# A change to a kernel

A Trainium2 kernel in Tile. Each change is traced through the code before it is run; then its result is given, and at the end why.

## The inputs

The reference program's inputs, by name, type and shape:

~~~text
r_user_embedding: float32 [1024, 128]
r_item_historical_embedding: float32 [1024, 100, 128]
r_item_embedding: float32 [1024, 128]
r_mask: int32 [1024, 100]
r_sequential_length: int32 [1024]
L0_rec_gru_Wih: float32 [384, 128]
L0_rec_gru_Whh: float32 [384, 128]
L0_rec_gru_bih: float32 [384]
L0_rec_gru_bhh: float32 [384]
L0_rec_att_W0: float32 [80, 512]
L0_rec_att_b0: float32 [80]
L0_rec_att_W1: float32 [40, 80]
L0_rec_att_b1: float32 [40]
L0_rec_att_W2: float32 [1, 40]
L0_rec_att_b2: float32 [1]
L0_rec_aug_Wr: float32 [128, 256]
L0_rec_aug_br: float32 [128]
L0_rec_aug_Wu: float32 [128, 256]
L0_rec_aug_bu: float32 [128]
L0_rec_aug_Wh: float32 [128, 256]
L0_rec_aug_bh: float32 [128]
L0_rec_ph_W0: float32 [200, 640]
L0_rec_ph_b0: float32 [200]
L0_rec_ph_W1: float32 [80, 200]
L0_rec_ph_b1: float32 [80]
L0_rec_ph_W2: float32 [1, 80]
L0_rec_ph_b2: float32 [1]
~~~

## The kernel

This version passes the check below.

~~~python
from contextlib import ExitStack
import concourse.bass as bass
import concourse.tile as tile
from concourse import mybir
from concourse.bass import ts
from concourse.masks import make_identity
from concourse._compat import with_exitstack
F32 = mybir.dt.float32
I32 = mybir.dt.int32
AF = mybir.ActivationFunctionType
ALU = mybir.AluOpType
AX = mybir.AxisListType
PSUM = bass.MemoryType.PSUM
DRAM = bass.MemoryType.DRAM
P = 128
B = 1024
T = 100
HB = 512
NH = B // HB
NG = B // P
A0, A1 = 80, 40
M0, M1 = 200, 80
MC = 100
RES = 16
@with_exitstack
def kernel_body(ctx: ExitStack, tc: tile.TileContext, a: dict, out: bass.AP):
    nc = tc.nc
    const = ctx.enter_context(tc.tile_pool(name="const", bufs=1))
    dram = ctx.enter_context(tc.tile_pool(name="dram", bufs=1, space=DRAM))
    resp = ctx.enter_context(tc.tile_pool(name="resp", bufs=1))
    keys_d = dram.tile([T - RES, P, B], F32, name="keys_d")
    mask_d = dram.tile([T, B], F32, name="mask_d")
    e_d = dram.tile([T, B], F32, name="e_d")
    att_d = dram.tile([T, B], F32, name="att_d")
    res = resp.tile([P, RES, B], F32, name="res")
    def load(name, shape, src=None, dt=F32):
        t = const.tile(shape, dt, name=name)
        nc.sync.dma_start(out=t, in_=a[name] if src is None else src)
        return t
    mask_ti = load("mask_ti", [T, B], dt=I32)
    wih = load("wih", [P, 3, P])
    whh = load("whh", [P, 3, P])
    bih = load("bih", [P, 3])
    bhh = load("bhh", [P, 3])
    item = load("item", [P, B])
    w0 = load("w0", [P, 4, A0])
    b0 = load("b0", [A0, 1])
    w1 = load("w1", [A0, A1])
    b1 = load("b1", [A1, 1])
    b2 = load("b2", [T, 1], a["b2"].partition_broadcast(T))
    w2 = const.tile([A1, 2 * T - 1], F32, name="w2")
    nc.vector.memset(w2, 0.0)
    nc.sync.dma_start(out=w2[:, T - 1 : T], in_=a["w2"])
    mask_tf = const.tile([T, B], F32, name="mask_tf")
    nc.vector.tensor_copy(mask_tf, mask_ti)
    nc.sync.dma_start(out=mask_d, in_=mask_tf)
    ident = const.tile([P, P], F32, name="ident")
    make_identity(nc, ident)
    ones = const.tile([T, P], F32, name="ones")
    nc.vector.memset(ones, 1.0)
    step_i = const.tile([P, 1], I32, name="step_i")
    nc.gpsimd.iota(step_i, pattern=[[0, 1]], base=0, channel_multiplier=1)
    step = const.tile([P, 1], F32, name="step")
    nc.vector.tensor_copy(step, step_i)
    brz = const.tile([P, 2], F32, name="brz")
    nc.vector.tensor_add(brz, bih[:, 0:2], bhh[:, 0:2])
    wk = const.tile([P, A0], F32, name="wk")
    nc.vector.tensor_add(wk, w0[:, 0, :], w0[:, 2, :])
    wq = const.tile([P, A0], F32, name="wq")
    nc.vector.tensor_sub(wq, w0[:, 1, :], w0[:, 2, :])
    hist = const.tile([P, B], F32, name="hist")
    nc.gpsimd.memset(hist, 0.0)
    h0 = const.tile([P, B], F32, name="h0")
    nc.vector.memset(h0, 0.0)
    q0 = const.tile([A0, B], F32, name="q0")
    s_t = const.tile([T, B], F32, name="s_t")
    with tc.tile_pool(name="xp", bufs=3) as xp, tc.tile_pool(
        name="hp", bufs=3
    ) as hp, tc.tile_pool(name="wp", bufs=2) as wp, tc.tile_pool(
        name="ps_s", bufs=1, space=PSUM
    ) as ps_s, tc.tile_pool(name="ps_g", bufs=4, space=PSUM) as ps_g, tc.tile_pool(
        name="ps_a", bufs=2, space=PSUM
    ) as ps_a:
        for i in range(NH):
            pq = ps_a.tile([A0, HB], F32, tag="a", name="pq")
            nc.tensor.matmul(pq, lhsT=wq, rhs=item[:, ts(i, HB)], start=True, stop=True)
            nc.scalar.activation(q0[:, ts(i, HB)], pq, AF.Identity, bias=b0)
        sc = [ps_s.tile([T, HB], F32, tag=f"sc{i}", name=f"sc{i}") for i in range(NH)]
        def gru(x, h, hn, cols):
            def gate(g, parts):
                ps = ps_g.tile([P, HB], F32, tag="g", name=f"ps{g}")
                for n, (w, v) in enumerate(parts):
                    nc.tensor.matmul(
                        ps,
                        lhsT=w[:, g, :],
                        rhs=v[:, cols],
                        start=(n == 0),
                        stop=(n == len(parts) - 1),
                    )
                return ps
            pr = gate(0, ((wih, x), (whh, h)))
            r = wp.tile([P, HB], F32, name="r")
            nc.scalar.activation(r, pr, AF.Sigmoid, bias=brz[:, 0:1])
            ph = gate(2, ((whh, h),))
            pi = gate(2, ((wih, x),))
            pz = gate(1, ((wih, x), (whh, h)))
            z = wp.tile([P, HB], F32, name="z")
            nc.scalar.activation(z, pz, AF.Sigmoid, bias=brz[:, 1:2])
            u = wp.tile([P, HB], F32, name="u")
            nc.vector.scalar_tensor_tensor(
                out=u, in0=ph, scalar=bhh[:, 2:3], in1=r, op0=ALU.add, op1=ALU.mult
            )
            nc.vector.tensor_add(u, pi, u)
            n = wp.tile([P, HB], F32, name="n")
            nc.scalar.activation(n, u, AF.Tanh, bias=bih[:, 2:3])
            d = wp.tile([P, HB], F32, name="d")
            nc.vector.tensor_sub(d, h[:, cols], n)
            nc.vector.tensor_mul(d, z, d)
            nc.vector.tensor_add(hn[:, cols], n, d)
        def score(t, k, i):
            cols = ts(i, HB)
            kq = wp.tile([P, HB], F32, name="kq")
            nc.vector.tensor_mul(kq, k[:, cols], item[:, cols])
            p0 = ps_a.tile([A0, HB], F32, tag="a", name="p0")
            nc.tensor.matmul(p0, lhsT=wk, rhs=k[:, cols], start=True, stop=False)
            nc.tensor.matmul(p0, lhsT=w0[:, 3, :], rhs=kq, start=False, stop=True)
            f0 = wp.tile([A0, HB], F32, name="f0")
            nc.vector.tensor_add(f0, p0, q0[:, cols])
            nc.scalar.activation(f0, f0, AF.Relu)
            p1 = ps_a.tile([A1, HB], F32, tag="a", name="p1")
            nc.tensor.matmul(p1, lhsT=w1, rhs=f0, start=True, stop=True)
            f1 = wp.tile([A1, HB], F32, name="f1")
            nc.scalar.activation(f1, p1, AF.Relu, bias=b1)
            nc.tensor.matmul(
                sc[i],
                lhsT=w2[:, T - 1 - t : 2 * T - 1 - t],
                rhs=f1,
                start=(t == 0),
                stop=(t == T - 1),
            )
        h = h0
        for t in range(T):
            x = xp.tile([P, B], F32, name="x")
            nc.sync.dma_start(out=x, in_=a["hist_x"][t])
            m = xp.tile([P, B], F32, name="m")
            nc.sync.dma_start(out=m, in_=mask_d[t].partition_broadcast(P))
            if t < T - RES:
                hn = hp.tile([P, B], F32, name="hn")
            else:
                hn = res[:, t - (T - RES), :]
            for i in range(NH):
                gru(x, h, hn, ts(i, HB))
            nc.gpsimd.tensor_mul(m, x, m)
            nc.gpsimd.tensor_add(hist, hist, m)
            for i in range(NH):
                score(t, hn, i)
            if t < T - RES:
                nc.sync.dma_start(out=keys_d[t], in_=hn)
            h = hn
        for i in range(NH):
            nc.scalar.activation(s_t[:, ts(i, HB)], sc[i], AF.Relu, bias=b2)
    wr = load("wr", [P, 2, P])
    wu = load("wu", [P, 2, P])
    wh = load("wh", [P, 2, P])
    br = load("br", [P, 1])
    bu = load("bu", [P, 1])
    bh = load("bh", [P, 1])
    user = load("user", [P, B])
    m0 = load("m0", [P, 5, M0])
    c0 = load("c0", [MC, M0 // MC])
    m1 = load("m1", [MC, M0 // MC, M1])
    c1 = load("c1", [M1, 1])
    m2 = load("m2", [M1, 1])
    c2 = load("c2", [1, 1])
    len_i = load("len_i", [P, B], a["len_i"].partition_broadcast(P), dt=I32)
    length = const.tile([P, B], F32, name="length")
    nc.vector.tensor_copy(length, len_i)
    with tc.tile_pool(name="sp", bufs=1) as sp, tc.tile_pool(
        name="kp", bufs=4
    ) as kp, tc.tile_pool(name="ps_t", bufs=2, space=PSUM) as ps_t, tc.tile_pool(
        name="ps_p", bufs=1, space=PSUM
    ) as ps_p:
        mask_i = sp.tile([P, NG, T], I32, name="mask_i")
        nc.sync.dma_start(out=mask_i, in_=a["mask"].rearrange("(g p) t -> p g t", p=P))
        on = sp.tile([P, NG, T], F32, name="on")
        nc.vector.tensor_scalar(on, mask_i, 1.0, None, ALU.is_equal)
        e = sp.tile([P, NG, T], F32, name="e")
        for g in range(0, NG, 4):
            pt = ps_t.tile([P, 4, P], F32, tag="t", name="pt")
            for j in range(4):
                nc.tensor.transpose(pt[:, j, :T], s_t[:, ts(g + j, P)], ident[:T, :T])
            nc.vector.tensor_mul(e[:, g : g + 4, :], pt[:, :, :T], on[:, g : g + 4, :])
        top = sp.tile([P, NG], F32, name="top")
        nc.vector.tensor_reduce(top, e, AX.X, ALU.max)
        nc.vector.tensor_sub(e, e, top.unsqueeze(2).to_broadcast([P, NG, T]))
        nc.scalar.activation(e, e, AF.Exp)
        nc.vector.tensor_mul(e, e, on)
        e_t = sp.tile([T, B], F32, name="e_t")
        for g in range(0, NG, 4):
            pe = ps_t.tile([T, 4, P], F32, tag="t", name="pe")
            for j in range(4):
                nc.tensor.transpose(pe[:, j, :], e[:, g + j, :], ident)
            nc.vector.tensor_copy(
                e_t[:, g * P : (g + 4) * P], pe.rearrange("t j p -> t (j p)")
            )
        nc.sync.dma_start(out=e_d, in_=e_t)
        rsum = sp.tile([P, B], F32, name="rsum")
        for i in range(NH):
            pl = ps_t.tile([P, HB], F32, tag="t", name="pl")
            nc.tensor.matmul(pl, lhsT=ones, rhs=e_t[:, ts(i, HB)], start=True, stop=True)
            nc.vector.reciprocal(rsum[:, ts(i, HB)], pl)
        pool = [ps_p.tile([P, HB], F32, tag=f"p{i}", name=f"pool{i}") for i in range(NH)]
        order = list(range(T - RES, T)) + list(range(T - RES))
        for n, t in enumerate(order):
            eb = kp.tile([P, B], F32, name="eb")
            nc.sync.dma_start(out=eb, in_=e_d[t].partition_broadcast(P))
            if t < T - RES:
                k = kp.tile([P, B], F32, name="k")
                nc.sync.dma_start(out=k, in_=keys_d[t])
            else:
                k = res[:, t - (T - RES), :]
            nc.vector.tensor_mul(eb, k, eb)
            for i in range(NH):
                nc.tensor.matmul(
                    pool[i],
                    lhsT=ident,
                    rhs=eb[:, ts(i, HB)],
                    start=(n == 0),
                    stop=(n == T - 1),
                )
        att = sp.tile([T, B], F32, name="att")
        for i in range(NH):
            cols = ts(i, HB)
            nc.vector.tensor_mul(att[:, cols], pool[i][:T, :], rsum[:T, cols])
        nc.vector.scalar_tensor_tensor(
            out=att,
            in0=length[:T, :],
            scalar=step[:T, :],
            in1=att,
            op0=ALU.is_gt,
            op1=ALU.mult,
        )
        nc.sync.dma_start(out=att_d, in_=att)
    with tc.tile_pool(name="kp3", bufs=3) as kp, tc.tile_pool(
        name="hp3", bufs=3
    ) as hp, tc.tile_pool(name="wp3", bufs=2) as wp, tc.tile_pool(
        name="ps3", bufs=8, space=PSUM
    ) as ps3:
        def augru(k, at, h, hn, cols):
            pr = ps3.tile([P, HB], F32, tag="g", name="pr")
            nc.tensor.matmul(pr, lhsT=wr[:, 1, :], rhs=k[:, cols], start=True, stop=False)
            nc.tensor.matmul(pr, lhsT=wr[:, 0, :], rhs=h[:, cols], start=False, stop=True)
            r = wp.tile([P, HB], F32, name="r")
            nc.scalar.activation(r, pr, AF.Sigmoid, bias=br)
            nc.vector.tensor_mul(r, h[:, cols], r)
            pu = ps3.tile([P, HB], F32, tag="g", name="pu")
            nc.tensor.matmul(pu, lhsT=wu[:, 1, :], rhs=k[:, cols], start=True, stop=False)
            nc.tensor.matmul(pu, lhsT=wu[:, 0, :], rhs=h[:, cols], start=False, stop=True)
            u = wp.tile([P, HB], F32, name="u")
            nc.scalar.activation(u, pu, AF.Sigmoid, bias=bu)
            nc.gpsimd.tensor_mul(u, u, at[:, cols])
            ph = ps3.tile([P, HB], F32, tag="g", name="ph")
            nc.tensor.matmul(ph, lhsT=wh[:, 1, :], rhs=k[:, cols], start=True, stop=False)
            nc.tensor.matmul(ph, lhsT=wh[:, 0, :], rhs=r, start=False, stop=True)
            d = wp.tile([P, HB], F32, name="d")
            nc.scalar.activation(d, ph, AF.Tanh, bias=bh)
            nc.vector.tensor_sub(d, d, h[:, cols])
            nc.vector.tensor_mul(d, u, d)
            nc.vector.tensor_add(hn[:, cols], h[:, cols], d)
        h = h0
        for t in range(T):
            at = kp.tile([P, B], F32, name="at")
            nc.sync.dma_start(out=at, in_=att_d[t].partition_broadcast(P))
            if t < T - RES:
                k = kp.tile([P, B], F32, name="k3")
                nc.sync.dma_start(out=k, in_=keys_d[t])
            else:
                k = res[:, t - (T - RES), :]
            if t < T - 1:
                hn = hp.tile([P, B], F32, name="hn3")
            else:
                hn = const.tile([P, B], F32, name="last")
            for i in range(NH):
                augru(k, at, h, hn, ts(i, HB))
            h = hn
    with tc.tile_pool(name="fp", bufs=1) as fp, tc.tile_pool(
        name="ps4", bufs=2, space=PSUM
    ) as ps4:
        rlen = fp.tile([P, B], F32, name="rlen")
        nc.vector.reciprocal(rlen, length)
        nc.vector.tensor_mul(hist, hist, rlen)
        cross = fp.tile([P, B], F32, name="cross")
        nc.vector.tensor_mul(cross, item, hist)
        comb = (user, item, hist, cross, h)
        y = fp.tile([1, B], F32, name="y")
        for i in range(NH):
            cols = ts(i, HB)
            f0 = fp.tile([MC, M0 // MC, HB], F32, name="g0", bufs=2)
            for j in range(M0 // MC):
                p0 = ps4.tile([MC, HB], F32, tag="p0", name="p0")
                for c, v in enumerate(comb):
                    nc.tensor.matmul(
                        p0,
                        lhsT=m0[:, c, ts(j, MC)],
                        rhs=v[:, cols],
                        start=(c == 0),
                        stop=(c == len(comb) - 1),
                    )
                nc.scalar.activation(f0[:, j, :], p0, AF.Sigmoid, bias=c0[:, j : j + 1])
            p1 = ps4.tile([M1, HB], F32, tag="p1", name="p1")
            for j in range(M0 // MC):
                nc.tensor.matmul(
                    p1,
                    lhsT=m1[:, j, :],
                    rhs=f0[:, j, :],
                    start=(j == 0),
                    stop=(j == M0 // MC - 1),
                )
            f1 = fp.tile([M1, HB], F32, name="g1", bufs=2)
            nc.scalar.activation(f1, p1, AF.Sigmoid, bias=c1)
            p2 = ps4.tile([1, HB], F32, tag="p2", name="p2")
            nc.tensor.matmul(p2, lhsT=m2, rhs=f1, start=True, stop=True)
            nc.scalar.activation(y[:, cols], p2, AF.Sigmoid, bias=c2)
        nc.sync.dma_start(out=out.rearrange("(o b) -> o b", o=1), in_=y)
def _laid_out(np, r):
    def blocks(w, k):
        return w.reshape(w.shape[0], k, -1).transpose(2, 1, 0)
    def gates(w):
        return w.reshape(3, P, P).transpose(2, 0, 1)
    w = {k[len("L0_rec_") :]: v for k, v in r.items() if k.startswith("L0_rec_")}
    d = {
        "hist_x": r["r_item_historical_embedding"].transpose(1, 2, 0),
        "user": r["r_user_embedding"].T,
        "item": r["r_item_embedding"].T,
        "mask": r["r_mask"],
        "mask_ti": r["r_mask"].T,
        "len_i": r["r_sequential_length"],
        "wih": gates(w["gru_Wih"]),
        "whh": gates(w["gru_Whh"]),
        "bih": w["gru_bih"].reshape(3, P).T,
        "bhh": w["gru_bhh"].reshape(3, P).T,
        "w0": blocks(w["att_W0"], 4),
        "b0": w["att_b0"].reshape(A0, 1),
        "w1": w["att_W1"].T,
        "b1": w["att_b1"].reshape(A1, 1),
        "w2": w["att_W2"].T,
        "b2": w["att_b2"],
        "wr": blocks(w["aug_Wr"], 2),
        "wu": blocks(w["aug_Wu"], 2),
        "wh": blocks(w["aug_Wh"], 2),
        "br": w["aug_br"].reshape(P, 1),
        "bu": w["aug_bu"].reshape(P, 1),
        "bh": w["aug_bh"].reshape(P, 1),
        "m0": blocks(w["ph_W0"], 5),
        "c0": w["ph_b0"].reshape(M0 // MC, MC).T,
        "m1": blocks(w["ph_W1"], M0 // MC),
        "c1": w["ph_b1"].reshape(M1, 1),
        "m2": w["ph_W2"].T,
        "c2": w["ph_b2"].reshape(1, 1),
    }
    return {k: np.ascontiguousarray(v) for k, v in d.items()}
def kernel(**inputs):
    import numpy as _np
    import concourse.bacc as _bacc
    import concourse.tile as _tile
    from concourse import mybir as _mybir
    from concourse.bass_utils import run_bass_kernel_spmd as _run
    nc = _bacc.Bacc("TRN2", target_bir_lowering=False, num_devices=1)
    arrays, args = {}, {}
    laid = _laid_out(_np, {k: _np.asarray(v) for k, v in inputs.items()})
    for name, v in laid.items():
        arrays[f"in_{name}"] = v
        args[name] = nc.dram_tensor(
            f"in_{name}", v.shape, _mybir.dt.from_np(v.dtype), kind="ExternalInput"
        ).ap()
    out = nc.dram_tensor("out_0", (B,), F32, kind="ExternalOutput").ap()
    with _tile.TileContext(nc) as tc:
        kernel_body(tc, args, out)
    r = _run(nc, [arrays], core_ids=[0])
    return r.results[0]["out_0"]
~~~

## The check

Each version is built for the chip and then run in the instruction-level simulator with its race detector on. The run must end, and the outputs must be finite and agree with the reference within bounds. A version can fail by a data race, a semaphore race, a deadlock, NaN or inf, wrong values, a read of memory that it has not written, or a refusal by the build. The simulator fills memory that was never written with NaN and refuses most reads of bytes that still belong to an earlier tile. Tile gives a tile its slot at its first write; tiles of one tag take their slots in the order in which the code first writes them, while other ready work may be reordered; a deadlock over slots is found when the kernel is built. The race detector takes semaphore waits and drains, with what follows from them, as order. Queue order serves between TensorE's matmuls and transposes, except in the row-tile case below; on another engine it does not order a compute instruction's write after an earlier compute instruction's read, whatever the distance. It also counts as data races, when nothing orders them, two engines on one PSUM bank and 32-partition quadrant, reads included; two matmuls from different row tiles of one tiling mode into one bank and quadrant; and two Pool instructions in which different Q7 cores both read or both write the same 16 partitions, the cores being counted from each operand's start partition. A wait on an engine's compute instruction covers its earlier compute instructions. Most reads of SBUF or PSUM bytes last written under another tensor's name are refused, padding included.

## Change 1, to the kernel above

~~~diff
--- before.py
+++ after.py
@@ -18,296 +18,335 @@
 HB = 512
 NH = B // HB
 NG = B // P
+GH = HB // P
 A0, A1 = 80, 40
 M0, M1 = 200, 80
 MC = 100
-RES = 16
+F1 = slice(0, A1)
+F0 = (slice(A1, 96), slice(97, 121))
+W0 = (slice(0, 96 - A1), slice(96 - A1, A0))
+SC = 96
+ENDS = (48, 92, T)
+LAG = 5
+GAP = 4
 @with_exitstack
 def kernel_body(ctx: ExitStack, tc: tile.TileContext, a: dict, out: bass.AP):
     nc = tc.nc
     const = ctx.enter_context(tc.tile_pool(name="const", bufs=1))
     dram = ctx.enter_context(tc.tile_pool(name="dram", bufs=1, space=DRAM))
-    resp = ctx.enter_context(tc.tile_pool(name="resp", bufs=1))
-    keys_d = dram.tile([T - RES, P, B], F32, name="keys_d")
+    keys_d = dram.tile([T, P, B], F32, name="keys_d")
     mask_d = dram.tile([T, B], F32, name="mask_d")
-    e_d = dram.tile([T, B], F32, name="e_d")
+    e_d = [dram.tile([P, B], F32, name=f"e_d{j}") for j in range(len(ENDS))]
     att_d = dram.tile([T, B], F32, name="att_d")
-    res = resp.tile([P, RES, B], F32, name="res")
     def load(name, shape, src=None, dt=F32):
         t = const.tile(shape, dt, name=name)
         nc.sync.dma_start(out=t, in_=a[name] if src is None else src)
         return t
-    mask_ti = load("mask_ti", [T, B], dt=I32)
     wih = load("wih", [P, 3, P])
     whh = load("whh", [P, 3, P])
     bih = load("bih", [P, 3])
     bhh = load("bhh", [P, 3])
+    pre = ctx.enter_context(tc.tile_pool(name="pre", bufs=1))
+    mask_ti = pre.tile([T, B], I32, name="mask_ti", tag="once")
+    nc.sync.dma_start(out=mask_ti, in_=a["mask_ti"])
     item = load("item", [P, B])
     w0 = load("w0", [P, 4, A0])
-    b0 = load("b0", [A0, 1])
-    w1 = load("w1", [A0, A1])
-    b1 = load("b1", [A1, 1])
-    b2 = load("b2", [T, 1], a["b2"].partition_broadcast(T))
-    w2 = const.tile([A1, 2 * T - 1], F32, name="w2")
-    nc.vector.memset(w2, 0.0)
-    nc.sync.dma_start(out=w2[:, T - 1 : T], in_=a["w2"])
-    mask_tf = const.tile([T, B], F32, name="mask_tf")
+    mask_tf = pre.tile([T, B], F32, name="mask_tf", tag="once2")
     nc.vector.tensor_copy(mask_tf, mask_ti)
     nc.sync.dma_start(out=mask_d, in_=mask_tf)
     ident = const.tile([P, P], F32, name="ident")
     make_identity(nc, ident)
-    ones = const.tile([T, P], F32, name="ones")
-    nc.vector.memset(ones, 1.0)
     step_i = const.tile([P, 1], I32, name="step_i")
     nc.gpsimd.iota(step_i, pattern=[[0, 1]], base=0, channel_multiplier=1)
     step = const.tile([P, 1], F32, name="step")
     nc.vector.tensor_copy(step, step_i)
     brz = const.tile([P, 2], F32, name="brz")
     nc.vector.tensor_add(brz, bih[:, 0:2], bhh[:, 0:2])
-    wk = const.tile([P, A0], F32, name="wk")
-    nc.vector.tensor_add(wk, w0[:, 0, :], w0[:, 2, :])
-    wq = const.tile([P, A0], F32, name="wq")
-    nc.vector.tensor_sub(wq, w0[:, 1, :], w0[:, 2, :])
+    wk = const.tile([P, P], F32, name="wk")
+    wkq = const.tile([P, P], F32, name="wkq")
+    wq = const.tile([P, P], F32, name="wq")
+    w12 = const.tile([P, P], F32, name="w12")
+    bm = const.tile([P, 1], F32, name="bm")
+    for w in (wk, wkq, wq, w12, bm):
+        nc.gpsimd.memset(w, 0.0)
+    for f, s in zip(F0, W0):
+        nc.vector.tensor_add(wk[:, f], w0[:, 0, s], w0[:, 2, s])
+        nc.vector.tensor_copy(wkq[:, f], w0[:, 3, s])
+        nc.vector.tensor_sub(wq[:, f], w0[:, 1, s], w0[:, 2, s])
+        nc.sync.dma_start(out=w12[f, F1], in_=a["w1"][s, :])
+        nc.sync.dma_start(out=bm[f, :], in_=a["b0"][s, :])
+    nc.sync.dma_start(out=w12[F1, SC : SC + 1], in_=a["w2"])
+    nc.sync.dma_start(out=bm[F1, :], in_=a["b1"])
+    nc.sync.dma_start(out=bm[SC : SC + 1, :], in_=a["b2"].partition_broadcast(1))
     hist = const.tile([P, B], F32, name="hist")
     nc.gpsimd.memset(hist, 0.0)
-    h0 = const.tile([P, B], F32, name="h0")
+    h0 = const.tile([P, HB], F32, name="h0")
     nc.vector.memset(h0, 0.0)
-    q0 = const.tile([A0, B], F32, name="q0")
-    s_t = const.tile([T, B], F32, name="s_t")
-    with tc.tile_pool(name="xp", bufs=3) as xp, tc.tile_pool(
-        name="hp", bufs=3
-    ) as hp, tc.tile_pool(name="wp", bufs=2) as wp, tc.tile_pool(
-        name="ps_s", bufs=1, space=PSUM
-    ) as ps_s, tc.tile_pool(name="ps_g", bufs=4, space=PSUM) as ps_g, tc.tile_pool(
-        name="ps_a", bufs=2, space=PSUM
-    ) as ps_a:
-        for i in range(NH):
-            pq = ps_a.tile([A0, HB], F32, tag="a", name="pq")
-            nc.tensor.matmul(pq, lhsT=wq, rhs=item[:, ts(i, HB)], start=True, stop=True)
-            nc.scalar.activation(q0[:, ts(i, HB)], pq, AF.Identity, bias=b0)
-        sc = [ps_s.tile([T, HB], F32, tag=f"sc{i}", name=f"sc{i}") for i in range(NH)]
-        def gru(x, h, hn, cols):
+    q0 = const.tile([P, B], F32, name="q0")
+    pooled = const.tile([P, B], F32, name="pooled")
+    y = const.tile([1, B], F32, name="y")
+    xp = ctx.enter_context(tc.tile_pool(name="xp", bufs=5))
+    hp = ctx.enter_context(tc.tile_pool(name="hp", bufs=8))
+    wp = ctx.enter_context(tc.tile_pool(name="wp", bufs=3))
+    sp = ctx.enter_context(tc.tile_pool(name="sp", bufs=2))
+    kp = ctx.enter_context(tc.tile_pool(name="kp", bufs=4))
+    ps = ctx.enter_context(tc.tile_pool(name="ps", bufs=6, space=PSUM))
+    pa = ctx.enter_context(tc.tile_pool(name="pa", bufs=2, space=PSUM))
+    for i in range(NH):
+        pq = pa.tile([P, HB], F32, tag="a", name="pq")
+        nc.tensor.matmul(pq, lhsT=wq, rhs=item[:, ts(i, HB)], start=True, stop=True)
+        nc.scalar.activation(q0[:, ts(i, HB)], pq, AF.Identity, bias=bm)
+    later = {}
+    def load_later():
+        mask_i = pre.tile([P, NG, T], I32, name="mask_i", tag="once")
+        nc.sync.dma_start(out=mask_i, in_=a["mask"].rearrange("(g p) t -> p g t", p=P))
+        on = const.tile([P, NG, T], F32, name="on")
+        nc.vector.tensor_scalar(on, mask_i, 1.0, None, ALU.is_equal)
+        later["on"] = on
+        for n, shape in (
+            ("wr", [P, 2, P]),
+            ("wu", [P, 2, P]),
+            ("wh", [P, 2, P]),
+            ("br", [P, 1]),
+            ("bu", [P, 1]),
+            ("bh", [P, 1]),
+            ("user", [P, B]),
+            ("m0", [P, 5, M0]),
+            ("c0", [MC, M0 // MC]),
+            ("m1", [MC, M0 // MC, M1]),
+            ("c1", [M1, 1]),
+            ("m2", [M1, 1]),
+            ("c2", [1, 1]),
+        ):
+            later[n] = load(n, shape)
+        len_i = pre.tile([P, B], I32, name="len_i", tag="once2")
+        nc.sync.dma_start(out=len_i, in_=a["len_i"].partition_broadcast(P))
+        length = const.tile([P, B], F32, name="length")
+        nc.vector.tensor_copy(length, len_i)
+        later["length"] = length
+    class Half:
+        def __init__(self, i):
+            self.i = i
+            self.cols = ts(i, HB)
+            self.h = None
+            self.mv = None
+            self.block = 0
+            self.s_b = None
+            self.todo = []
+        def gru(self, t):
+            cols = self.cols
+            x = xp.tile([P, HB], F32, name="x")
+            nc.sync.dma_start(out=x, in_=a["hist_x"][t][:, cols])
+            m = xp.tile([P, HB], F32, name="m")
+            nc.sync.dma_start(out=m, in_=mask_d[t, cols].partition_broadcast(P))
+            h = self.h
+            hn = hp.tile([P, HB], F32, tag="h", name="hn")
             def gate(g, parts):
-                ps = ps_g.tile([P, HB], F32, tag="g", name=f"ps{g}")
+                p = ps.tile([P, HB], F32, tag="g", name=f"ps{g}")
                 for n, (w, v) in enumerate(parts):
                     nc.tensor.matmul(
-                        ps,
+                        p,
                         lhsT=w[:, g, :],
-                        rhs=v[:, cols],
+                        rhs=v,
                         start=(n == 0),
                         stop=(n == len(parts) - 1),
                     )
-                return ps
-            pr = gate(0, ((wih, x), (whh, h)))
+                return p
+            both = ((wih, x), (whh, h)) if t else ((wih, x),)
+            pr = gate(0, both)
             r = wp.tile([P, HB], F32, name="r")
             nc.scalar.activation(r, pr, AF.Sigmoid, bias=brz[:, 0:1])
-            ph = gate(2, ((whh, h),))
+            if t:
+                ph = gate(2, ((whh, h),))
             pi = gate(2, ((wih, x),))
-            pz = gate(1, ((wih, x), (whh, h)))
+            pz = gate(1, both)
             z = wp.tile([P, HB], F32, name="z")
             nc.scalar.activation(z, pz, AF.Sigmoid, bias=brz[:, 1:2])
             u = wp.tile([P, HB], F32, name="u")
-            nc.vector.scalar_tensor_tensor(
-                out=u, in0=ph, scalar=bhh[:, 2:3], in1=r, op0=ALU.add, op1=ALU.mult
-            )
+            if t:
+                nc.vector.scalar_tensor_tensor(
+                    out=u, in0=ph, scalar=bhh[:, 2:3], in1=r, op0=ALU.add, op1=ALU.mult
+                )
+            else:
+                nc.vector.tensor_scalar_mul(u, r, bhh[:, 2:3])
             nc.vector.tensor_add(u, pi, u)
             n = wp.tile([P, HB], F32, name="n")
             nc.scalar.activation(n, u, AF.Tanh, bias=bih[:, 2:3])
             d = wp.tile([P, HB], F32, name="d")
-            nc.vector.tensor_sub(d, h[:, cols], n)
+            nc.vector.tensor_sub(d, h if t else h0, n)
             nc.vector.tensor_mul(d, z, d)
-            nc.vector.tensor_add(hn[:, cols], n, d)
-        def score(t, k, i):
-            cols = ts(i, HB)
-            kq = wp.tile([P, HB], F32, name="kq")
-            nc.vector.tensor_mul(kq, k[:, cols], item[:, cols])
-            p0 = ps_a.tile([A0, HB], F32, tag="a", name="p0")
-            nc.tensor.matmul(p0, lhsT=wk, rhs=k[:, cols], start=True, stop=False)
-            nc.tensor.matmul(p0, lhsT=w0[:, 3, :], rhs=kq, start=False, stop=True)
-            f0 = wp.tile([A0, HB], F32, name="f0")
-            nc.vector.tensor_add(f0, p0, q0[:, cols])
-            nc.scalar.activation(f0, f0, AF.Relu)
-            p1 = ps_a.tile([A1, HB], F32, tag="a", name="p1")
-            nc.tensor.matmul(p1, lhsT=w1, rhs=f0, start=True, stop=True)
-            f1 = wp.tile([A1, HB], F32, name="f1")
-            nc.scalar.activation(f1, p1, AF.Relu, bias=b1)
-            nc.tensor.matmul(
-                sc[i],
-                lhsT=w2[:, T - 1 - t : 2 * T - 1 - t],
-                rhs=f1,
-                start=(t == 0),
-                stop=(t == T - 1),
+            nc.vector.tensor_add(hn, n, d)
+            nc.gpsimd.tensor_mul(m, x, m)
+            nc.gpsimd.tensor_add(hist[:, cols], hist[:, cols], m)
+            nc.sync.dma_start(out=keys_d[t][:, cols], in_=hn)
+            self.h = hn
+        def attend(self, t):
+            parts = []
+            if t < T:
+                kq = wp.tile([P, HB], F32, name="kq")
+                nc.vector.tensor_mul(kq, self.h, item[:, self.cols])
+                parts += [(wk, self.h), (wkq, kq)]
+            if self.mv is not None:
+                parts += [(w12, self.mv)]
+            p = pa.tile([P, HB], F32, tag="a", name="pm")
+            for n, (w, v) in enumerate(parts):
+                nc.tensor.matmul(
+                    p, lhsT=w, rhs=v, start=(n == 0), stop=(n == len(parts) - 1)
+                )
+            f = wp.tile([P, HB], F32, name="f")
+            nc.vector.tensor_add(f, p, q0[:, self.cols])
+            mv = wp.tile([P, HB], F32, name="mv", bufs=4)
+            nc.scalar.activation(mv, f, AF.Relu)
+            self.mv = mv
+            s = t - 2
+            if s < 0:
+                return
+            a0 = ENDS[self.block - 1] if self.block else 0
+            if s == a0:
+                self.s_b = sp.tile([P, HB], F32, name="s_b")
+            nc.sync.dma_start(out=self.s_b[s - a0 : s - a0 + 1, :], in_=mv[SC : SC + 1, :])
+            if s == ENDS[self.block] - 1:
+                self.softmax()
+        def softmax(self):
+            j = self.block
+            a0, a1 = (ENDS[j - 1] if j else 0), ENDS[j]
+            n, last = a1 - a0, a1 == T
+            on = later["on"][:, self.i * GH : (self.i + 1) * GH, a0:a1]
+            e = sp.tile([P, GH, P], F32, name="e")
+            pt = pa.tile([P, GH, P], F32, tag="a", name="pt")
+            for g in range(GH):
+                nc.tensor.transpose(
+                    pt[:, g, :n], self.s_b[:n, ts(g, P)], ident[:n, :n]
+                )
+            nc.vector.tensor_mul(e[:, :, :n], pt[:, :, :n], on)
+            top = sp.tile([P, GH], F32, name="top")
+            nc.vector.tensor_reduce(top, e[:, :, :n], AX.X, ALU.max)
+            if j:
+                nc.vector.tensor_max(top, top, self.top)
+                nc.vector.tensor_sub(e[:, :, n], self.top, top)
+            nc.vector.tensor_sub(
+                e[:, :, :n], e[:, :, :n], top.unsqueeze(2).to_broadcast([P, GH, n])
             )
-        h = h0
-        for t in range(T):
-            x = xp.tile([P, B], F32, name="x")
-            nc.sync.dma_start(out=x, in_=a["hist_x"][t])
-            m = xp.tile([P, B], F32, name="m")
-            nc.sync.dma_start(out=m, in_=mask_d[t].partition_broadcast(P))
-            if t < T - RES:
-                hn = hp.tile([P, B], F32, name="hn")
+            rows = n + (1 if j else 0)
+            nc.scalar.activation(e[:, :, :rows], e[:, :, :rows], AF.Exp)
+            nc.vector.tensor_mul(e[:, :, :n], e[:, :, :n], on)
+            den = sp.tile([P, GH], F32, name="den")
+            nc.vector.tensor_reduce(den, e[:, :, :n], AX.X, ALU.add)
+            if j:
+                old = sp.tile([P, GH], F32, name="old")
+                nc.vector.tensor_mul(old, self.den, e[:, :, n])
+                nc.vector.tensor_add(den, den, old)
+            if last:
+                nc.vector.reciprocal(e[:, :, rows], den)
+                rows += 1
+            self.top, self.den = top, den
+            pe = pa.tile([P, GH, P], F32, tag="a", name="pe")
+            for g in range(GH):
+                nc.tensor.transpose(pe[:rows, g, :], e[:, g, :rows], ident)
+            e_t = sp.tile([P, HB], F32, name="e_t")
+            nc.vector.tensor_copy(e_t[:rows, :], pe[:rows].rearrange("t g p -> t (g p)"))
+            nc.sync.dma_start(out=e_d[j][:rows, self.cols], in_=e_t[:rows, :])
+            if j:
+                self.todo.append((j, n, None))
+            self.todo += [(j, t - a0, t) for t in range(a0, a1)]
+            if last:
+                self.todo.append((j, n + 1, None))
+            self.block += 1
+        def pool(self, count):
+            for _ in range(min(count, len(self.todo))):
+                j, row, t = self.todo.pop(0)
+                eb = kp.tile([P, HB], F32, name="eb")
+                nc.sync.dma_start(out=eb, in_=e_d[j][row, self.cols].partition_broadcast(P))
+                acc = pooled[:, self.cols]
+                if t is None:
+                    nc.vector.tensor_mul(acc, acc, eb)
+                    continue
+                k = kp.tile([P, HB], F32, name="k")
+                nc.sync.dma_start(out=k, in_=keys_d[t][:, self.cols])
+                if t == 0:
+                    nc.vector.tensor_mul(acc, k, eb)
+                else:
+                    nc.vector.tensor_mul(eb, k, eb)
+                    nc.vector.tensor_add(acc, acc, eb)
+        def weights(self):
+            att = sp.tile([T, HB], F32, name="att")
+            nc.vector.scalar_tensor_tensor(
+                out=att,
+                in0=later["length"][:T, self.cols],
+                scalar=step[:T, :],
+                in1=pooled[:T, self.cols],
+                op0=ALU.is_gt,
+                op1=ALU.mult,
+            )
+            nc.sync.dma_start(out=att_d[:, self.cols], in_=att)
+        def augru(self, t):
+            cols = self.cols
+            wr, wu, wh = later["wr"], later["wu"], later["wh"]
+            at = kp.tile([P, HB], F32, name="at")
+            nc.sync.dma_start(out=at, in_=att_d[t, cols].partition_broadcast(P))
+            k = kp.tile([P, HB], F32, name="k3")
+            nc.sync.dma_start(out=k, in_=keys_d[t][:, cols])
+            h = self.h if t else None
+            hn = hp.tile([P, HB], F32, tag="h", name="hn3")
+            def gate(w, v, name):
+                p = ps.tile([P, HB], F32, tag="g", name=name)
+                nc.tensor.matmul(p, lhsT=w[:, 1, :], rhs=k, start=True, stop=v is None)
+                if v is not None:
+                    nc.tensor.matmul(p, lhsT=w[:, 0, :], rhs=v, start=False, stop=True)
+                return p
+            r = None
+            if t:
+                pr = gate(wr, h, "pr")
+                r = wp.tile([P, HB], F32, tag="r", name="r3")
+                nc.scalar.activation(r, pr, AF.Sigmoid, bias=later["br"])
+                nc.vector.tensor_mul(r, h, r)
+            pu = gate(wu, h, "pu")
+            u = wp.tile([P, HB], F32, tag="u", name="u3")
+            nc.scalar.activation(u, pu, AF.Sigmoid, bias=later["bu"])
+            nc.gpsimd.tensor_mul(u, u, at)
+            ph = gate(wh, r, "ph")
+            d = wp.tile([P, HB], F32, tag="d", name="d3")
+            nc.scalar.activation(d, ph, AF.Tanh, bias=later["bh"])
+            if t:
+                nc.vector.tensor_sub(d, d, h)
+                nc.vector.tensor_mul(d, u, d)
+                nc.vector.tensor_add(hn, h, d)
             else:
-                hn = res[:, t - (T - RES), :]
-            for i in range(NH):
-                gru(x, h, hn, ts(i, HB))
-            nc.gpsimd.tensor_mul(m, x, m)
-            nc.gpsimd.tensor_add(hist, hist, m)
-            for i in range(NH):
-                score(t, hn, i)
-            if t < T - RES:
-                nc.sync.dma_start(out=keys_d[t], in_=hn)
-            h = hn
-        for i in range(NH):
-            nc.scalar.activation(s_t[:, ts(i, HB)], sc[i], AF.Relu, bias=b2)
-    wr = load("wr", [P, 2, P])
-    wu = load("wu", [P, 2, P])
-    wh = load("wh", [P, 2, P])
-    br = load("br", [P, 1])
-    bu = load("bu", [P, 1])
-    bh = load("bh", [P, 1])
-    user = load("user", [P, B])
-    m0 = load("m0", [P, 5, M0])
-    c0 = load("c0", [MC, M0 // MC])
-    m1 = load("m1", [MC, M0 // MC, M1])
-    c1 = load("c1", [M1, 1])
-    m2 = load("m2", [M1, 1])
-    c2 = load("c2", [1, 1])
-    len_i = load("len_i", [P, B], a["len_i"].partition_broadcast(P), dt=I32)
-    length = const.tile([P, B], F32, name="length")
-    nc.vector.tensor_copy(length, len_i)
-    with tc.tile_pool(name="sp", bufs=1) as sp, tc.tile_pool(
-        name="kp", bufs=4
-    ) as kp, tc.tile_pool(name="ps_t", bufs=2, space=PSUM) as ps_t, tc.tile_pool(
-        name="ps_p", bufs=1, space=PSUM
-    ) as ps_p:
-        mask_i = sp.tile([P, NG, T], I32, name="mask_i")
-        nc.sync.dma_start(out=mask_i, in_=a["mask"].rearrange("(g p) t -> p g t", p=P))
-        on = sp.tile([P, NG, T], F32, name="on")
-        nc.vector.tensor_scalar(on, mask_i, 1.0, None, ALU.is_equal)
-        e = sp.tile([P, NG, T], F32, name="e")
-        for g in range(0, NG, 4):
-            pt = ps_t.tile([P, 4, P], F32, tag="t", name="pt")
-            for j in range(4):
-                nc.tensor.transpose(pt[:, j, :T], s_t[:, ts(g + j, P)], ident[:T, :T])
-            nc.vector.tensor_mul(e[:, g : g + 4, :], pt[:, :, :T], on[:, g : g + 4, :])
-        top = sp.tile([P, NG], F32, name="top")
-        nc.vector.tensor_reduce(top, e, AX.X, ALU.max)
-        nc.vector.tensor_sub(e, e, top.unsqueeze(2).to_broadcast([P, NG, T]))
-        nc.scalar.activation(e, e, AF.Exp)
-        nc.vector.tensor_mul(e, e, on)
-        e_t = sp.tile([T, B], F32, name="e_t")
-        for g in range(0, NG, 4):
-            pe = ps_t.tile([T, 4, P], F32, tag="t", name="pe")
-            for j in range(4):
-                nc.tensor.transpose(pe[:, j, :], e[:, g + j, :], ident)
-            nc.vector.tensor_copy(
-                e_t[:, g * P : (g + 4) * P], pe.rearrange("t j p -> t (j p)")
+                nc.vector.tensor_mul(hn, u, d)
+            self.h = hn
+        def features(self):
+            cols = self.cols
+            rlen = wp.tile([P, HB], F32, tag="n", name="rlen")
+            nc.vector.reciprocal(rlen, later["length"][:, cols])
+            nc.vector.tensor_mul(hist[:, cols], hist[:, cols], rlen)
+            cross = const.tile([P, HB], F32, name=f"cross{self.i}")
+            nc.gpsimd.tensor_mul(cross, item[:, cols], hist[:, cols])
+            self.cross = cross
+        def predict(self):
+            cols = self.cols
+            m0, m1 = later["m0"], later["m1"]
+            comb = (
+                later["user"][:, cols],
+                item[:, cols],
+                hist[:, cols],
+                self.cross,
+                self.h,
             )
-        nc.sync.dma_start(out=e_d, in_=e_t)
-        rsum = sp.tile([P, B], F32, name="rsum")
-        for i in range(NH):
-            pl = ps_t.tile([P, HB], F32, tag="t", name="pl")
-            nc.tensor.matmul(pl, lhsT=ones, rhs=e_t[:, ts(i, HB)], start=True, stop=True)
-            nc.vector.reciprocal(rsum[:, ts(i, HB)], pl)
-        pool = [ps_p.tile([P, HB], F32, tag=f"p{i}", name=f"pool{i}") for i in range(NH)]
-        order = list(range(T - RES, T)) + list(range(T - RES))
-        for n, t in enumerate(order):
-            eb = kp.tile([P, B], F32, name="eb")
-            nc.sync.dma_start(out=eb, in_=e_d[t].partition_broadcast(P))
-            if t < T - RES:
-                k = kp.tile([P, B], F32, name="k")
-                nc.sync.dma_start(out=k, in_=keys_d[t])
-            else:
-                k = res[:, t - (T - RES), :]
-            nc.vector.tensor_mul(eb, k, eb)
-            for i in range(NH):
-                nc.tensor.matmul(
-                    pool[i],
-                    lhsT=ident,
-                    rhs=eb[:, ts(i, HB)],
-                    start=(n == 0),
-                    stop=(n == T - 1),
-                )
-        att = sp.tile([T, B], F32, name="att")
-        for i in range(NH):
-            cols = ts(i, HB)
-            nc.vector.tensor_mul(att[:, cols], pool[i][:T, :], rsum[:T, cols])
-        nc.vector.scalar_tensor_tensor(
-            out=att,
-            in0=length[:T, :],
-            scalar=step[:T, :],
-            in1=att,
-            op0=ALU.is_gt,
-            op1=ALU.mult,
-        )
-        nc.sync.dma_start(out=att_d, in_=att)
-    with tc.tile_pool(name="kp3", bufs=3) as kp, tc.tile_pool(
-        name="hp3", bufs=3
-    ) as hp, tc.tile_pool(name="wp3", bufs=2) as wp, tc.tile_pool(
-        name="ps3", bufs=8, space=PSUM
-    ) as ps3:
-        def augru(k, at, h, hn, cols):
-            pr = ps3.tile([P, HB], F32, tag="g", name="pr")
-            nc.tensor.matmul(pr, lhsT=wr[:, 1, :], rhs=k[:, cols], start=True, stop=False)
-            nc.tensor.matmul(pr, lhsT=wr[:, 0, :], rhs=h[:, cols], start=False, stop=True)
-            r = wp.tile([P, HB], F32, name="r")
-            nc.scalar.activation(r, pr, AF.Sigmoid, bias=br)
-            nc.vector.tensor_mul(r, h[:, cols], r)
-            pu = ps3.tile([P, HB], F32, tag="g", name="pu")
-            nc.tensor.matmul(pu, lhsT=wu[:, 1, :], rhs=k[:, cols], start=True, stop=False)
-            nc.tensor.matmul(pu, lhsT=wu[:, 0, :], rhs=h[:, cols], start=False, stop=True)
-            u = wp.tile([P, HB], F32, name="u")
-            nc.scalar.activation(u, pu, AF.Sigmoid, bias=bu)
-            nc.gpsimd.tensor_mul(u, u, at[:, cols])
-            ph = ps3.tile([P, HB], F32, tag="g", name="ph")
-            nc.tensor.matmul(ph, lhsT=wh[:, 1, :], rhs=k[:, cols], start=True, stop=False)
-            nc.tensor.matmul(ph, lhsT=wh[:, 0, :], rhs=r, start=False, stop=True)
-            d = wp.tile([P, HB], F32, name="d")
-            nc.scalar.activation(d, ph, AF.Tanh, bias=bh)
-            nc.vector.tensor_sub(d, d, h[:, cols])
-            nc.vector.tensor_mul(d, u, d)
-            nc.vector.tensor_add(hn[:, cols], h[:, cols], d)
-        h = h0
-        for t in range(T):
-            at = kp.tile([P, B], F32, name="at")
-            nc.sync.dma_start(out=at, in_=att_d[t].partition_broadcast(P))
-            if t < T - RES:
-                k = kp.tile([P, B], F32, name="k3")
-                nc.sync.dma_start(out=k, in_=keys_d[t])
-            else:
-                k = res[:, t - (T - RES), :]
-            if t < T - 1:
-                hn = hp.tile([P, B], F32, name="hn3")
-            else:
-                hn = const.tile([P, B], F32, name="last")
-            for i in range(NH):
-                augru(k, at, h, hn, ts(i, HB))
-            h = hn
-    with tc.tile_pool(name="fp", bufs=1) as fp, tc.tile_pool(
-        name="ps4", bufs=2, space=PSUM
-    ) as ps4:
-        rlen = fp.tile([P, B], F32, name="rlen")
-        nc.vector.reciprocal(rlen, length)
-        nc.vector.tensor_mul(hist, hist, rlen)
-        cross = fp.tile([P, B], F32, name="cross")
-        nc.vector.tensor_mul(cross, item, hist)
-        comb = (user, item, hist, cross, h)
-        y = fp.tile([1, B], F32, name="y")
-        for i in range(NH):
-            cols = ts(i, HB)
-            f0 = fp.tile([MC, M0 // MC, HB], F32, name="g0", bufs=2)
+            f0 = sp.tile([MC, M0 // MC, HB], F32, name="g0", bufs=1)
             for j in range(M0 // MC):
-                p0 = ps4.tile([MC, HB], F32, tag="p0", name="p0")
+                p0 = pa.tile([MC, HB], F32, tag="a", name="p0")
                 for c, v in enumerate(comb):
                     nc.tensor.matmul(
                         p0,
                         lhsT=m0[:, c, ts(j, MC)],
-                        rhs=v[:, cols],
+                        rhs=v,
                         start=(c == 0),
                         stop=(c == len(comb) - 1),
                     )
-                nc.scalar.activation(f0[:, j, :], p0, AF.Sigmoid, bias=c0[:, j : j + 1])
-            p1 = ps4.tile([M1, HB], F32, tag="p1", name="p1")
+                nc.scalar.activation(
+                    f0[:, j, :], p0, AF.Sigmoid, bias=later["c0"][:, j : j + 1]
+                )
+            p1 = ps.tile([M1, HB], F32, tag="g", name="p1")
             for j in range(M0 // MC):
                 nc.tensor.matmul(
                     p1,
@@ -316,12 +355,37 @@
                     start=(j == 0),
                     stop=(j == M0 // MC - 1),
                 )
-            f1 = fp.tile([M1, HB], F32, name="g1", bufs=2)
-            nc.scalar.activation(f1, p1, AF.Sigmoid, bias=c1)
-            p2 = ps4.tile([1, HB], F32, tag="p2", name="p2")
-            nc.tensor.matmul(p2, lhsT=m2, rhs=f1, start=True, stop=True)
-            nc.scalar.activation(y[:, cols], p2, AF.Sigmoid, bias=c2)
-        nc.sync.dma_start(out=out.rearrange("(o b) -> o b", o=1), in_=y)
+            f1 = wp.tile([M1, HB], F32, tag="n", name="g1")
+            nc.scalar.activation(f1, p1, AF.Sigmoid, bias=later["c1"])
+            p2 = ps.tile([1, HB], F32, tag="g", name="p2")
+            nc.tensor.matmul(p2, lhsT=later["m2"], rhs=f1, start=True, stop=True)
+            nc.scalar.activation(y[:, cols], p2, AF.Sigmoid, bias=later["c2"])
+            nc.sync.dma_start(
+                out=out.rearrange("(o b) -> o b", o=1)[:, cols], in_=y[:, cols]
+            )
+    halves = [Half(i) for i in range(NH)]
+    for tick in range(2 * T + GAP + LAG):
+        if tick == 2:
+            load_later()
+        now = [(half, tick - LAG * half.i) for half in halves]
+        for half, s in now:
+            if 0 <= s < T:
+                half.gru(s)
+            elif T + GAP <= s < 2 * T + GAP:
+                half.augru(s - T - GAP)
+        for half, s in now:
+            if 0 <= s < T:
+                half.attend(s)
+                half.pool(2 if len(half.todo) > T - s else 1)
+            elif s == T:
+                half.attend(T)
+                half.attend(T + 1)
+                half.pool(len(half.todo))
+                half.weights()
+            elif s == T + GAP + 10:
+                half.features()
+            elif s == 2 * T + GAP - 1:
+                half.predict()
 def _laid_out(np, r):
     def blocks(w, k):
         return w.reshape(w.shape[0], k, -1).transpose(2, 1, 0)
~~~

### Trace

1. Hunks in the diff's order.
- Constants: `RES` goes; `GH`=4, `F1`=0:40, `F0`=(40:96, 97:121), `W0`=(0:56, 56:80), `SC`=96, `ENDS`=(48, 92, 100), `LAG`=5, `GAP`=4.
- DRAM: `keys_d` holds all 100 steps, `e_d` becomes three [128, 1024] tiles, `res` goes.
- Pool `pre` (bufs=1): tags `once`, `once2`, each used by two tiles.
- `wk`, `wkq`, `wq`, `w12` [128, 128] and `bm` [128, 1]: Pool memset, then slices written by VectorE and DMA.
- All pools stay open to the end: `xp` 5, `hp` 8, `wp` 3, `sp` 2, `kp` 4, PSUM `ps` 6 (tag g), `pa` 2 (tag a).
- `gru`, `augru`: one half at a time, t=0 drops the h terms.
- `attend`: three MLP layers in one PSUM tile, output `mv` (bufs=4), row 96 copied to `s_b`.
- `softmax`: blockwise, carries `self.top`, `self.den`; `pool` accumulates into `pooled` in SBUF.
- `features`, `predict`, output DMA per half; a tick loop with half 1 five ticks behind.

2. Space. PSUM: 6 + 2 tiles of at most 2 KiB = 8 banks, the whole of PSUM. SBUF per partition: `const` about 52 KiB; `pre` 8; `xp` 2 tags × 5 × 2 = 20; `hp` 16; `wp` tags r, z, u, n, d, kq, f = 7 × 3 × 2 = 42, plus `mv` 8; `sp` s_b, e, e_t, att 4 each, g0 4, small tiles under 1; `kp` 4 tags × 4 × 2 = 32. Total about 199 KiB. The Trainium skill, SBUF — State Buffer, gives about 208 KiB usable, so 9 KiB remain.

3. Packed weights. Do the slices match? `F0` widths 56 and 24, `W0` widths 56 and 24. VectorE writes `wk[:, f]` on the free axis from partition 0. The writes that start at partitions 40, 96 and 97 (`w12[f, F1]`, `bm[f, :]`, `bm[SC : SC + 1, :]`) are DMAs. `nc.gpsimd.memset(w, 0.0)` covers each tile whole, so columns 121:128 are zero, not NaN. Every Pool operand starts at partition 0 over 128 partitions, so each Q7 core keeps its own 16.

4. `attend` by hand. `q0` rows 0:40 = b1, row 96 = b2, rows `F0` = wq·item + b0. `w12` feeds only output rows 0:40 and 96.
- t=0: `mv` None; rows `F0` = f0(0); rows 0:40 = relu(b1), finite filler.
- t=1: rows 0:40 = f1(0); row 96 filler, s=-1 returns.
- t=2: row 96 = relu(w2·f1(0) + b2), s=0, stored in `s_b` row 0.
- t=100: only `w12`; f1(99), score 98. t=101: score 99, s=99=`ENDS[2]`-1 fires the last softmax.
The scores line up. Two halves each hold one `mv` while writing the next: three live of four slots.

5. `s_b` slots (bufs=2, both halves share the name). Half 0 writes its first at tick 2, half 1 at tick 7. Half 0's softmax runs at s=47 (tick 49); its transposes are the last readers. Its next `s_b` is first written at s=48 (tick 50) and takes the freed slot. Rows read, `[:n]` with n=48, 44, 8, are all written by `self.s_b[s - a0 : ...]`.

6. `top` slots. `top = sp.tile([P, GH], F32, name="top")` carries no `bufs` and no per-half name, so both halves share 2 slots of `sp`. First writes in code order:
- A: half 0, j=0, tick 49, slot 1.
- B: half 1, j=0, tick 54, slot 2.
- C: half 0, j=1, s=91, t=93, tick 93.
- D: half 1, j=1, tick 98.
`self.top, self.den = top, den` keeps A and B. Question: is a slot free when `nc.vector.tensor_reduce(top, e[:, :, :n], AX.X, ALU.max)` first writes C? A's remaining readers are `nc.vector.tensor_max(top, top, self.top)` and `nc.vector.tensor_sub(e[:, :, n], self.top, top)` of tick 93; both read C too, so they follow C's first write. B's remaining readers are the same two lines at tick 98; they read D, which needs a slot of its own and is written after C by tag order. Neither A nor B can be released before C is written, and C cannot be written until one is. Three tiles must be live in two slots: a cycle that no reordering breaks.

7. `den` slots. Same sharing, bufs=2. The old `den` is read by `nc.vector.tensor_mul(old, self.den, e[:, :, n])`, which does not read the new `den`, so reordering alone could free a slot for this tag. But it reads `e[:, :, n]`, written from the new `top`, so it stands behind the cycle of step 6. No separate fault is needed.

8. Softmax values, were it to run. j=0: rows=48. j=1: column 44 = exp(old top − top), rows=45. j=2: column 8 the rescale, column 9 `reciprocal(den)`, rows=10. Every transposed column is written first, and `pe[:rows]` is what the copy reads. `todo` names rows n and n+1, matching those columns. `on` comes from `load_later()` at tick 2, well before tick 49. `pt` and `pe` have TensorE as writer, then VectorE as the only reader.

9. `pool` counts for one half. At s=49 `todo` has 48, T−s=51, one pop per tick; 44 pops through s=92 leave 4. At s=93, 45 are added: 49 > 7, two pops per tick, 35 left after s=99. At s=100, 10 more are added and all are popped. First-in order puts the rescale after all of the earlier block. `t == 0` is the first pop and writes `acc` before any read. `keys_d[t]` is stored in `gru(t)` earlier, through a DRAM pool tile.

10. Remaining places. `pre`: `mask_ti` is last read by the copy and `mask_tf` by the `mask_d` store, both before tick 2's reuse. At t=0, h=0 gives u = r·bhh, d = 0 − n, and hn = u·d in `augru`; these equal the old formulas. Tag g may hold `ph`, `pi`, `pz` together, within 6. `features` runs at s=114, after the last `hist` add, and before `predict` at s=203. `g0` with bufs=1 is fully read in half 0's `predict` before half 1 writes it. On whether the builder accepts `tensor_max` and the strided output `e[:, :, n]`, the Trainium skill does not say.

11. Weighing. Space fits, values trace correctly, and each new read has a prior writer. The `top` tag needs three live tiles at half 0's second block with two slots; this holds on every schedule and is found when the kernel is built, before any simulation. A refusal for space or an operand is only possible and ranks below. The forecast is a deadlock over slots at tick 93.

Verdict before the run: it deadlocks (chance of passing: 3 in 100).

### Result

The version deadlocked.

~~~text
DeadlockException: Deadlock detected!
Tile k3_10076 (needed by I-10077, InstDMACopy from kernel.py::288) is waiting for a slot of tag 'k3' (without tag= or offset=, a tile's tag is its name) of pool 'kp' (bufs=4); all of that tag's slots are held by k3_10026, k3_10051, k3_9623, k3_9692.
Tile k_8749 (needed by I-8750, InstDMACopy from kernel.py::265) is waiting for a slot of tag 'k' (without tag= or offset=, a tile's tag is its name) of pool 'kp' (bufs=4); all of that tag's slots are held by k_8630, k_8647, k_8726, k_8732.
Tile top_8400 (needed by I-8401, InstTensorReduce from kernel.py::223) is waiting for a slot of tag 'top' (without tag= or offset=, a tile's tag is its name) of pool 'sp' (bufs=2); all of that tag's slots are held by top_4162, top_4651.
Tile kq_8614 (needed by I-8615, InstTensorTensor from kernel.py::187) is waiting for a slot of tag 'kq' (without tag= or offset=, a tile's tag is its name) of pool 'wp' (bufs=3); all of that tag's slots are held by kq_8432, kq_8511, kq_8535.
Tile hn_8788 (needed by I-8811, InstTensorTensor from kernel.py::178) is waiting for a slot of tag 'h' of pool 'hp' (bufs=8); all of that tag's slots are held by hn_8355, hn_8453, hn_8484, hn_8556, hn_8587, hn_8655, hn_8686, hn_8757.
Tile x_9513 (needed by I-9514, InstDMACopy from kernel.py::139) is waiting for a slot of tag 'x' (without tag= or offset=, a tile's tag is its name) of pool 'xp' (bufs=5); all of that tag's slots are held by x_8886, x_8990, x_9021, x_9099, x_9459.
If the tiles on a line above must be live at the same time, raise bufs= for their tag or give some of them another tag.
  line 441, in kernel: with _tile.TileContext(nc) as tc:
~~~

## Trying a fix

Step 6 found it: `top_8400`, first written by I-8401 (`tensor_reduce`), waits while `top_4162` and `top_4651`, A and B there, hold both slots of `sp`. The other lines queue behind. Old and new `top` per half need room; `den`, carried alike, is widened too.

~~~diff
--- before.py
+++ after.py
@@ -220,5 +220,5 @@
                 )
             nc.vector.tensor_mul(e[:, :, :n], pt[:, :, :n], on)
-            top = sp.tile([P, GH], F32, name="top")
+            top = sp.tile([P, GH], F32, name="top", bufs=4)
             nc.vector.tensor_reduce(top, e[:, :, :n], AX.X, ALU.max)
             if j:
@@ -231,5 +231,5 @@
             nc.scalar.activation(e[:, :, :rows], e[:, :, :rows], AF.Exp)
             nc.vector.tensor_mul(e[:, :, :n], e[:, :, :n], on)
-            den = sp.tile([P, GH], F32, name="den")
+            den = sp.tile([P, GH], F32, name="den", bufs=4)
             nc.vector.tensor_reduce(den, e[:, :, :n], AX.X, ALU.add)
             if j:
~~~

At most three `top` tiles are live: both halves' carried ones and the new one. The same count holds for `den`, so four slots break the cycle. The extra tiles hold 16 bytes per partition each, against about 9 KiB left. Other tags release their tiles in code order within their counts. The message came after tracing, so `tensor_max` was accepted. What remains is a race or a wrong value that the build stop hid. Chance of passing: 87 in 100.

The patched version passed the check.

The run confirms that four slots each for `top` and `den` let the build finish and the outputs agree; the patched version was not run on a chip. The patch cures the fault: each half's kept tile and the new one fit, and nothing of the change or its overlap is given up, only a few bytes of SBUF. The `den` line was not run alone, so its need is not proven.

## Why change 1 failed

Tiles of one tag that must be live together each need a slot. The rule is Tile's, echoed in the message's last advice: a tile keeps its slot until its last reader is done, and first writes within a tag keep code order, so a kept tile whose last reader also reads its successor cannot make room for it. The earlier kernel had no such case: it wrote `top` once, for all of `NG`, and carried nothing from one block to the next.

On a chip. The build stops while the instructions are being ordered, so no program exists and nothing reaches a chip.

The trace in hindsight. Step 6 decided it: the four first writes at ticks 49, 54, 93 and 98 recount correctly, and the message bears out its count of slots. Step 7's remark that reordering could free a `den` slot rests on Tile reordering other ready work; the patched version raises `den` as well, so it stays not run. The patched version keeps `tensor_max` and the output `e[:, :, n]`, so step 10's doubt about the builder is settled, and it fits in SBUF with more slots than step 2 counted.

To carry over. When a tile is kept across loop trips and read by the instruction that updates its successor, count the slots of its tag as one kept tile per interleaved stream sharing the name, plus the new one. Compare that count with `bufs`.
